# A change to a kernel

A Trainium2 kernel in raw Bass. Each change is traced through the code before it is run; then its result is given, and at the end why.

## The inputs

The reference program's inputs, by name, type and shape:

~~~text
L0_attn_x: float32 [4, 512, 128]
L0_attn_W_in: float32 [128, 512]
L0_attn_conv_w: float32 [256, 1, 4]
L0_attn_conv_b: float32 [256]
L0_attn_W_x: float32 [256, 40]
L0_attn_W_dt: float32 [8, 256]
L0_attn_b_dt: float32 [256]
L0_attn_A_log: float32 [256, 16]
L0_attn_D: float32 [256]
L0_attn_W_out: float32 [256, 128]
L0_ffn_gate_w: float32 [128, 32]
L0_ffn_gate_bias: float32 [32]
L0_ffn_shared_gate_w: float32 [128, 256]
L0_ffn_shared_down_w: float32 [128, 128]
L0_ffn_expert_gate_w: float32 [32, 128, 128]
L0_ffn_expert_down_w: float32 [32, 64, 128]
L1_attn_wq: float32 [128, 128]
L1_attn_wk: float32 [128, 128]
L1_attn_wv: float32 [128, 128]
L1_attn_wo: float32 [128, 128]
L1_attn_Aq: float32 [128, 8]
L1_attn_Bq: float32 [8, 128]
L1_attn_Av: float32 [128, 8]
L1_attn_Bv: float32 [8, 128]
L1_ffn_w_gate: int32 [384, 128]
L1_ffn_w_up: int32 [384, 128]
L1_ffn_w_down: int32 [128, 384]
~~~

## The kernel

This version passes the check below. Parts that the changes do not touch are left out, as marked.

~~~python
# ... lines 1 to 4 stand in the diff
BF16 = mybir.dt.bfloat16
I32 = mybir.dt.int32
U32 = mybir.dt.uint32
ALU = mybir.AluOpType
ACT = mybir.ActivationFunctionType
AX_X = mybir.AxisListType.X
P = 128
BATCH, SEQ = 4, 512
TILES = BATCH * SEQ // P
TPB = SEQ // P
HALVES = 2
STATES = 16
TAPS = 4
PAD = TAPS - 1
DT_RANK = 8
BC = 2 * STATES
PARTS = 3
EXPERTS, TOPK, EH = 32, 4, 64
PAIRS = EXPERTS // 2
SHARED = PAIRS
EPS = 1e-5
# ... lines 26 to 32 stand in the diff
MASKED = -1e30
N_STORES = 6
SCALE = float(DH) ** -0.5
def prepare(nc, D, T, ctx):
    sb = lambda n, s, d=F32: ctx.enter_context(nc.sbuf_tensor(n, s, d))
    sem = lambda n: ctx.enter_context(nc.semaphore(n))
    bank = ctx.enter_context(nc.psum_tensor("bank0", [P, 8, 512], F32))
    XI, RES, BCB, Z = 0, 2, 5, 6
    TURN, LOGITS = 4, 5
    logits = bank[:, LOGITS, :]
# ... lines 43 to 53 left out
    scores = sb("scores", [P, TILES, EXPERTS])
# ... lines 55 to 68 left out
    LOW = PARTS * BC
# ... lines 70 to 80 left out
    xtm, xnP, combT, A = T["xtm"], T["xnP"], T["combT"], T["A"]
    uD, sres, delta, du, bc = T["u"], T["sres"], T["delta"], T["du"], T["bc"]
    x_in = [sem(f"x_in{g}") for g in range(BATCH)]
    ident_in, small_in, win_in, proj_in = sem("ident_in"), sem("small_in"), sem("win_in"), sem("proj_in")
    eps_set, pads_set, a_ready, a_neg, tap_ready = (sem(n) for n in ("eps_set", "pads_set", "a_ready", "a_neg", "tap_ready"))
    stat_done, aggr_done, std_done, rstd_done, xn_ready, turned, xnT_ready = (sem(n) for n in (
        "stat_done", "aggr_done", "std_done", "rstd_done", "xn_ready", "turned", "xnT_ready"))
    logits_ready, scores_ready, top_done, route, comb_parts, comb_turned, comb_ready = (sem(n) for n in (
        "logits_ready", "scores_ready", "top_done", "route", "comb_parts", "comb_turned", "comb_ready"))
    xi_ready, res_ready, u_ready, sres_ready, dt_low_ready, bc_ready, z_ready = (sem(n) for n in (
        "xi_ready", "res_ready", "u_ready", "sres_ready", "dt_low_ready", "bc_ready", "z_ready"))
    conv_step, conv_ready, conv0_ready, u0_ready = (sem(n) for n in ("conv_step", "conv_ready", "conv0_ready",
                                                                     "u0_ready"))
    bc_step, bc_parts, abs_done, expz_done, softlog_ready, zpos_done, delta_ready, du_ready, skip_ready = (
        sem(n) for n in ("bc_step", "bc_parts", "abs_done", "expz_done", "softlog_ready", "zpos_done",
# ... lines 96 to 104 left out
    def _(sp):
        def load_x(b):
            sp.dma_start(xtm[:, b * TPB:(b + 1) * TPB, :], x_dram[b]).then_inc(x_in[b], 16)
        load_x(0)
        sp.dma_start(T["ident"][:], D["ident"]).then_inc(ident_in, 16)
        load_x(1)
        sp.dma_start(W_in[:], D["W_in"]).then_inc(win_in, 16)
        sp.dma_start(taps[:], D["taps"]).then_inc(win_in, 16)
        load_x(2)
        load_x(3)
        for dst, name in proj:
            sp.dma_start(dst, D[name]).then_inc(proj_in, 16)
        for dst, src in T["expert_loads"]:
            sp.dma_start(dst, src).then_inc(T["experts_in"], 16)
        sp.wait_ge(T["experts_in"], 16 * len(T["expert_loads"]))
    @block.gpsimd
    def _(pool):
        nc.gpsimd.memset(eps[:], EPS).then_inc(eps_set, 1)
        nc.gpsimd.memset(xnP[:, :, 0:PAD], 0.0).then_inc(pads_set, 1)
        for dst, name in small:
            pool.dma_start(dst[:], D[name]).then_inc(small_in, 16)
# ... lines 126 to 137 left out
    def _(act):
# ... lines 139 to 163 left out
        def absolute(b):
            constant_wait(b)
            act.wait_ge(z_ready, b + 1)
            for k in range(HALVES):
                ins = nc.scalar.activation(delta[:, b, k, :], bank[:, Z + k, :], ACT.Abs, bias=b_dt[:, k:k + 1])
# ... lines 169 to 214 left out
    def _(dve):
# ... lines 216 to 222 left out
        def normalise(b):
            t = slice(b * TPB, (b + 1) * TPB)
            dve.wait_ge(std_done, b + 1)
            nc.vector.reciprocal(rstd[:, t], std[:, t]).then_inc(rstd_done, 1)
            dve.wait_ge(rstd_done, b + 1)
            for n in range(b * TPB, (b + 1) * TPB):
                last = nc.vector.tensor_scalar(xn[:, n, :], xtm[:, n, :], mean_var[:, n, 0:1], rstd[:, n:n + 1],
                                               ALU.subtract, ALU.mult)
            last.then_inc(xn_ready, 1)
        statistics(0)
        for b in range(BATCH):
# ... lines 234 to 236 left out
            if b == 0:
                dve.wait_ge(win_in, 32)
                for k in range(TAPS):
                    ins = nc.vector.tensor_tensor(W_tap[:, k, :], W_in[:, 0:P], taps[:, k, :], ALU.mult)
# ... lines 241 to 254 left out
        def split_rows(b):
            dve.wait_ge(bc_ready, b + 1)
            src = bank[0:PARTS * BC, BCB, :]
# ... lines 258 to 267 left out
        def positive(b):
            dve.wait_ge(abs_done, b + 1)
            for k in range(HALVES):
                ins = nc.vector.tensor_scalar(zpos[:, b, k, :], bank[:, Z + k, :], b_dt[:, k:k + 1], 0.0,
# ... lines 272 to 325 left out
        def finish(b):
            dve.wait_ge(softlog_ready, b + 1)
            nc.vector.tensor_tensor(delta[:, b], zpos[:, b], delta[:, b], ALU.add).then_inc(delta_ready, 1)
            if b % 2:
                dve.wait_ge(delta_ready, b + 1)
                nc.vector.tensor_tensor(du[:, b], delta[:, b], u[:, b], ALU.mult).then_inc(du_ready, 1)
# ... lines 332 to 344 left out
    def _(pe):
        def turn(b):
            pe.wait_ge(xn_ready, b + 1)
            for n in range(TPB):
                last = nc.tensor.transpose(bank[:, TURN + b, n * P:(n + 1) * P], xn[:, b * TPB + n, :], T["ident"][:])
            last.then_inc(turned, 1)
        def in_proj(b, first):
# ... lines 352 to 357 left out
            for tap in range(TAPS):
                mm = nc.tensor.matmul(bank[:, XI, :], W_tap[:, tap, :], xnP[:, b, tap:tap + SEQ],
# ... lines 360 to 363 left out
            for k in range(HALVES):
                mm = nc.tensor.matmul(bank[:, RES + k, :], W_in[:, (2 + k) * P:(3 + k) * P], xnP[:, b, PAD:],
                                      start=True, stop=True)
            mm.then_inc(res_ready, 1)
        def b_and_c(b, first):
# ... lines 369 to 371 left out
            for k in range(HALVES):
                mm = nc.tensor.matmul(bank[0:LOW + DT_RANK, BCB, :], W_x[:, k, :], u[:, b, k, :],
                                      start=(k == 0), stop=(k == 1))
            mm.then_inc(bc_ready, 1)
        def z(b):
# ... lines 377 to 379 left out
            for k in range(HALVES):
                mm = nc.tensor.matmul(bank[:, Z + k, :], W_dt[LOW:, k * P:(k + 1) * P], dt_low[LOW:, :],
# ... lines 382 to 394 left out
        for n in range(TILES):
            cols = slice(PAD + (n % TPB) * P, PAD + (n % TPB + 1) * P)
            last = nc.tensor.matmul(logits[:, n * EXPERTS:(n + 1) * EXPERTS], xnP[:, n // TPB, cols], gate_w[:],
# ... lines 398 to 407 left out
        def turn_weights(r):
            for n in range(ROUND):
                last = nc.tensor.transpose(comb_t[0:PARTS * EXPERTS, n * P:(n + 1) * P],
# ... lines 411 to 419 left out
def mix(nc, T, ctx):
    sb = lambda n, s, d=F32: ctx.enter_context(nc.sbuf_tensor(n, s, d))
    sem = lambda n: ctx.enter_context(nc.semaphore(n))
    bank = ctx.enter_context(nc.psum_tensor("bank1", [P, 8, 512], F32))
# ... lines 424 to 528 left out
    def _(act):
        def decay(b, i):
            for k in range(HALVES):
                ins = nc.scalar.activation(dA[:, i % 8, k, k:], delta[:, b, k, k:], ACT.Exp, scale=A[:, k, i:i + 1])
# ... lines 533 to 583 left out
    def _(dve):
# ... lines 585 to 588 left out
        with dve.Fori(0, BATCH) as b:
            def expert_hidden(i):
# ... lines 591 to 596 left out
                dst = hidden if i < SHARED else weighted
                nc.vector.tensor_tensor(dst[:, i % 2, :], silu_g[:, slot(i), :], bank[:, V_BANK, :],
                                        ALU.mult).then_inc(hidden_done, 1)
            for i in range(N):
# ... lines 601 to 607 left out
                nc.vector.tensor_tensor_scan(row(h[:, i % 2]), row(dA[:, i % 8]), row(dBu[:, i % 2]), 0.0,
                                             ALU.mult, ALU.add).then_inc(scan_done, 1)
# ... lines 610 to 618 left out
    def _(pool):
        nc.gpsimd.memset(hC[:, 1], 0.0).then_inc(added, 1)
        with pool.Fori(0, BATCH) as b:
            for i in range(N):
# ... lines 623 to 632 left out
                nc.gpsimd.tensor_tensor(acc[:, b], acc[:, b], hC[:, i % 2], ALU.add).then_inc(added, 1)
# ... lines 634 to 637 left out
def layer1_front(nc, D, T, ctx):
    sb = lambda n, s, d=F32: ctx.enter_context(nc.sbuf_tensor(n, s, d))
    sem = lambda n: ctx.enter_context(nc.semaphore(n))
    bank = ctx.enter_context(nc.psum_tensor("bank2", [P, 8, 512], F32))
    MAMBA, MIXED, XN, LORA = 1, (0, 5), (6, 7), 1
    X_BANK, ROT_BANK, VAL_BANK, HG_BANK, HV_BANK = 0, 1, 5, 6, 7
    xtm, ident, v_all = T["xtm"], T["ident"], T["v_all"]
    mixed = sb("mixed", [P, 2, SEQ])
    w_int = sb("w_int", [P, 3, HIDDEN], I32)
    w_ffn = sb("w_ffn", [P, 3, HIDDEN])
# ... lines 648 to 668 left out
    qk_parts = T["qk_parts"]
    w_in, masks_in, lora_ready, w_ready, eps_set, rows_set, w_cast = (sem(n) for n in (
        "w1_in", "masks_in", "lora_ready", "w_ready", "eps1_set", "rows_set", "w_cast"))
    mamba_ready, mixed_ready, mixed_turned, x1_ready = (sem(n) for n in (
        "mamba_ready", "mixed_ready", "mixed_turned", "x1_ready"))
    stat_done, aggr_done, std_done, rstd_done, xn_ready, turned, xnT_ready, now_ready = (sem(n) for n in (
        "stat1_done", "aggr1_done", "std1_done", "rstd1_done", "xn1_ready", "turned1", "xnT1_ready", "now_ready"))
    hg_ready, hv_ready, silu_ready, hid_done, down_ready, x2_done = (sem(n) for n in (
        "hg_ready", "hv_ready", "silu1_ready", "hid_done", "down_ready", "x2_done"))
    rot_ready, v_ready, v_kept, cos_done, sin_done, rot_done, hi_done, rest_done, mid_done, parts_ready = (
        sem(n) for n in ("rot_ready", "v1_ready", "v_kept", "cos_done", "sin_done", "rot_done", "hi_done",
# ... lines 680 to 684 left out
    def batches(eng, body):
        with eng.Fori(0, BATCH - 1) as b:
# ... lines 687 to 689 left out
    def _(sp):
        for dst, name in ((lora_a[:, 0, :], "Aq_t"), (lora_a[:, 1, :], "Av_t"),
                          (lora_b[:, 0, :], "Bq"), (lora_b[:, 1, :], "Bv"), (w_q[:], "wq"), (w_k[:], "wk"),
                          (w_v[:], "wv"), (w_int[:], "w_ffn"), (cos[:], "cos"), (sin[:], "sin")):
            sp.dma_start(dst, D[name]).then_inc(w_in, 16)
        sp.dma_start(T["masks"][:], D["masks"]).then_inc(masks_in, 16)
        def store_parts(b, out):
            sp.wait_ge(parts_ready, b + 1)
            for c, n in ((0, 3), (3, 2), (5, 1)):
                dst = T["q_stack"][b, :, :, c:c + n, :].rearrange("h r c t -> (h r) c t")
                sp.dma_start(dst, qk_parts[:, b, 0, 0:n, :]).then_inc(out, 16)
            for c, part, n in ((0, 0, 3), (3, 1, 2), (5, 2, 1)):
                dst = T["k_stack"][b, :, :, c:c + n, :].rearrange("h r c t -> (h r) c t")
                src = qk_parts[:, b, 1, part:part + 1, :].to_broadcast([P, n, SEQ])
# ... lines 704 to 712 stand in the diff
    @block.gpsimd
    def _(pool):
        nc.gpsimd.memset(eps[:], EPS).then_inc(eps_set, 1)
# ... lines 716 to 723 stand in the diff
            pool.wait_ge(rows_set, 1)
            pool.wait_ge(cos_done, b + 1)
            pool.wait_ge(sin_done, b + 1)
            nc.gpsimd.tensor_tensor(rot_c[:], rot_c[:], rot_s[:], ALU.add).then_inc(rot_done, 1)
            if not last:
                pool.wait_ge(rows_set, 1)
                pool.wait_ge(v_ready, b + 1)
                nc.gpsimd.tensor_copy(xnT_now[:], xnT[:, nxt, :]).then_inc(now_ready, 1)
        batches(pool, body)
        pool.wait_ge(rot_done, BATCH)
    @block.scalar
    def _(act):
        for b in range(BATCH):
            t = slice(b * TPB, (b + 1) * TPB)
            act.wait_ge(aggr_done, (b + 1) * TPB)
# ... lines 739 to 741 left out
            if b == 0:
                act.wait_ge(w_in, 16 * n_w)
                for m in range(3):
                    ins = nc.scalar.activation(w_ffn[:, m, :], w_int[:, m, :], ACT.Copy, scale=QUANT)
                ins.then_inc(w_cast, 1)
            if b > 0:
                act.wait_ge(turned, b)
                nc.scalar.copy(xnT[:, b - 1, :], bank[:, XN[(b - 1) % 2], :]).then_inc(xnT_ready, 1)
        act.wait_ge(turned, BATCH)
        nc.scalar.copy(xnT[:, BATCH - 1, :], bank[:, XN[(BATCH - 1) % 2], :]).then_inc(xnT_ready, 1)
# ... lines 752 to 754 left out
        def body(b, nxt, last):
            silu(b, 1)
            silu(b, 2)
            act.wait_ge(rows_set, 1)
# ... lines 759 to 767 left out
    def _(dve):
        def layer_norm_input(b):
            dve.wait_ge(mixed_turned, b + 1)
            xs = xtm[:, b * TPB:(b + 1) * TPB, :]
            nc.vector.tensor_tensor(xs, xs, bank[:, MIXED[b % 2], :].rearrange("p (n c) -> p n c", c=P),
                                    ALU.add).then_inc(x1_ready, 1)
            dve.wait_ge(x1_ready, b + 1)
            for n in range(b * TPB, (b + 1) * TPB):
                nc.vector.bn_stats(stats[:, n, :], xtm[:, n, :]).then_inc(stat_done, 1)
# ... lines 777 to 779 left out
        def normalise(b):
            t = slice(b * TPB, (b + 1) * TPB)
            dve.wait_ge(std_done, b + 1)
            nc.vector.reciprocal(rstd[:, t], std[:, t]).then_inc(rstd_done, 1)
            dve.wait_ge(rstd_done, b + 1)
            for n in range(b * TPB, (b + 1) * TPB):
                ins = nc.vector.tensor_scalar(xn[:, n, :], xtm[:, n, :], mean_var[:, n, 0:1], rstd[:, n:n + 1],
                                              ALU.subtract, ALU.mult)
            ins.then_inc(xn_ready, 1)
        for b in range(BATCH):
# ... lines 790 to 792 left out
            nc.vector.tensor_tensor(mixed[:, b % 2, :], T["delta"][:, b, 0, :], bank[:, MAMBA + b, :],
                                    ALU.add).then_inc(mixed_ready, 1)
# ... lines 795 to 800 left out
        for w, k in ((w_q, 0), (w_v, 1)):
            nc.vector.scalar_tensor_tensor(out=w[:], in0=bank[:, LORA, k * P:(k + 1) * P], scalar=LORA_SCALE,
                                           in1=w[:], op0=ALU.mult, op1=ALU.add).then_inc(w_ready, 1)
# ... lines 804 to 818 left out
        def split(b):
            hi, mid, low = (qk_parts[:, b, :, m, :] for m in range(PARTS))
            dve.wait_ge(lora_ready, 1)
            dve.wait_ge(rot_done, b + 1)
            nc.vector.tensor_copy(hi, rot_c[:]).then_inc(hi_done, 1)
            dve.wait_ge(hi_done, b + 1)
            nc.vector.tensor_tensor(rot_s[:], rot_c[:], hi, ALU.subtract).then_inc(rest_done, 1)
            dve.wait_ge(lora_ready, 1)
            dve.wait_ge(rest_done, b + 1)
            nc.vector.tensor_copy(mid, rot_s[:]).then_inc(mid_done, 1)
            dve.wait_ge(mid_done, b + 1)
            nc.vector.tensor_tensor(low, rot_s[:], mid, ALU.subtract).then_inc(parts_ready, 1)
        def body(b, nxt, last):
# ... lines 832 to 842 left out
            nc.vector.tensor_tensor(xs, xs, bank[:, X_BANK, :].rearrange("p (n c) -> p n c", c=P),
                                    ALU.add).then_inc(x2_done, 1)
# ... lines 845 to 851 left out
    def _(pe):
        def mamba(b):
            for k in range(HALVES):
                mm = nc.tensor.matmul(bank[:, MAMBA + b, :], T["w_out"][:, k, :], T["u"][:, b, k, :],
                                      start=(k == 0), stop=(k == 1))
            mm.then_inc(mamba_ready, 1)
        def turn_mixed(b):
# ... lines 859 to 861 left out
            for n in range(TPB):
                mm = nc.tensor.transpose(bank[:, MIXED[b % 2], n * P:(n + 1) * P], mixed[:, b % 2, n * P:(n + 1) * P],
                                         ident[:])
            mm.then_inc(mixed_turned, 1)
        def turn_xn(b):
# ... lines 867 to 869 left out
            for n in range(TPB):
                mm = nc.tensor.transpose(bank[:, XN[b % 2], n * P:(n + 1) * P], xn[:, b * TPB + n, :], ident[:])
            mm.then_inc(turned, 1)
# ... lines 873 to 878 left out
        for k in range(2):
            mm = nc.tensor.matmul(bank[:, LORA, k * P:(k + 1) * P], lora_a[:, k, :], lora_b[:, k, :],
                                  start=True, stop=True)
        mm.then_inc(lora_ready, 1)
        def gate(b, m):
# ... lines 884 to 887 left out
            nc.tensor.matmul(bank[:, HG_BANK, :], w_ffn[:, 0, w], rhs, start=True, stop=True).then_inc(hg_ready, 1)
        def up(b, m):
# ... lines 890 to 893 left out
            nc.tensor.matmul(bank[:, HV_BANK, :], w_ffn[:, 1, w], rhs, start=True, stop=True).then_inc(hv_ready, 1)
        def rotated(b):
            for k, w in enumerate((w_q, w_k, w_qs, w_ks)):
                mm = nc.tensor.matmul(bank[:, ROT_BANK + k, :], w[:], xnT[:, b, :], start=True, stop=True)
            mm.then_inc(rot_ready, 1)
        def body(b, nxt, last):
# ... lines 900 to 903 left out
            for n in range(TPB):
                mm = nc.tensor.matmul(bank[:, VAL_BANK, n * P:(n + 1) * P], xnT_now[:, n * P:(n + 1) * P], w_v[:],
                                      start=True, stop=True)
            mm.then_inc(v_ready, 1)
# ... lines 908 to 913 left out
            for n in range(TPB):
                for m in range(C):
                    mm = nc.tensor.matmul(bank[:, X_BANK, n * P:(n + 1) * P], hid[:, m, n * P:(n + 1) * P],
                                          w_ffn[:, 2, m * P:(m + 1) * P], start=(m == 0), stop=(m == C - 1))
            mm.then_inc(down_ready, 1)
            if not last:
# ... lines 920 to 923 left out
        turn_xn(1)
        pe.wait_ge(w_ready, 6)
        pe.wait_ge(xnT_ready, 1)
        pe.wait_ge(mixed_ready, BATCH)
        rotated(0)
        turn_xn(2)
        turn_xn(3)
        pe.wait_ge(w_cast, 1)
        pe.wait_ge(xnT_ready, BATCH)
# ... lines 933 to 944 stand in the diff
    bank = ctx.enter_context(nc.psum_tensor("bank3", [P, 8, 512], F32))
# ... lines 946 to 963 stand in the diff
    attT = sb("attT", [P, SEQ])
    result = sb("result", [P, NQ, P])
    stack_in = T["stack_in"]
    m_in = [sem(f"m_in{k}") for k in range(2)]
    s1_ready, max_done, neg_step, neg_ready, m_turned, neg_t_ready = (sem(n) for n in (
# ... lines 969 to 1232 stand in the diff
        def tensors(stack, table):
            for name, (shape, dt) in table.items():
                T[name] = stack.enter_context(nc.sbuf_tensor(name, shape, dt))
        tensors(ctx, {
            "xtm": ([P, TILES, P], F32), "ident": ([P, P], F32), "identb": ([P, P], BF16),
            "u": ([P, BATCH, HALVES, SEQ], F32), "delta": ([P, BATCH, HALVES, SEQ], F32),
            "w_out": ([P, HALVES, P], F32)})
        T["experts_in"] = ctx.enter_context(nc.semaphore("experts_in"))
        with ExitStack() as layer0:
            loaded = {
                "sel_bc": ([PARTS * BC, BC, P], BF16), "sel_pair": ([PARTS * EXPERTS, PAIRS, P], BF16),
                "gate_g": ([P, PAIRS, P], F32), "gate_v": ([P, PAIRS, P], F32), "down": ([P, PAIRS, P], F32),
                "shared_gate": ([P, 2 * P], F32), "shared_down": ([P, P], F32)}
            tensors(layer0, loaded)
            tensors(layer0, {
                "xnP": ([P, BATCH, PAD + SEQ], F32), "combT": ([PARTS * EXPERTS, BATCH * SEQ], BF16),
                "A": ([P, HALVES, STATES], F32), "sres": ([P, BATCH, HALVES, SEQ], F32),
                "du": ([P, BATCH, HALVES, SEQ], F32), "bc": ([PARTS * BC, BATCH, SEQ], BF16)})
            T["expert_loads"] = [(T[name][:], D[name]) for name in loaded] + [(T["w_out"][:], D["W_out"])]
            with ExitStack() as stage:
                prepare(nc, D, T, stage)
            with ExitStack() as stage:
                mix(nc, T, stage)
# ... lines 1256 to 1263 stand in the diff
            T["stack_in"] = [layer1.enter_context(nc.semaphore(f"stack_in{g}")) for g in range(GROUPS)]
            with ExitStack() as stage:
                layer1_front(nc, D, T, stage)
            with ExitStack() as stage:
                attention(nc, D, T, out, stage)
def kernel(**inputs):
    import ml_dtypes
    import numpy as np
    import concourse.bacc as bacc
    from concourse import mybir as mb
    from concourse.bass_utils import run_bass_kernel_spmd
    I = {k: np.asarray(v) for k, v in inputs.items()}
# ... lines 1276 to 1278 left out
    ident = np.eye(P, dtype=np.float32)
    sel_bc = np.zeros((PARTS, BC, BC, P), np.float32)
    sel_pair = np.zeros((PARTS, EXPERTS, PAIRS, 2, EH), np.float32)
    for r in range(BC):
        sel_bc[:, r, r, :] = 1
    for e in range(EXPERTS):
        sel_pair[:, e, e // 2, e % 2, :] = 1
    w_x = halves(I["L0_attn_W_x"])
    gate = I["L0_ffn_expert_gate_w"].transpose(1, 0, 2)
    theta = (np.arange(SEQ, dtype=np.float32)[:, None]
             / np.float32(10000.0) ** (np.arange(0, DH, 2, dtype=np.float32) / DH)[None, :])
    spread = lambda t: np.tile(np.repeat(t.T, 2, axis=0), (HEADS, 1))
    sign = np.tile(np.array([-1, 1], np.float32), P // 2)[:, None]
    later = np.triu(np.full((P, P), MASKED, np.float32), k=1)
    ffn = np.stack([I["L1_ffn_w_gate"].T, I["L1_ffn_w_up"].T,
# ... lines 1294 to 1300 stand in the diff
        "taps": np.broadcast_to(I["L0_attn_conv_w"][0:P, 0, :].T[None], (P, TAPS, P)),
        "conv_b": halves(I["L0_attn_conv_b"]), "tap_columns": I["L0_attn_conv_w"][P:, 0, :],
        "W_x": np.concatenate([w_x[:, :, DT_RANK:]] * PARTS + [w_x[:, :, 0:DT_RANK]], axis=2), "W_dt": I["L0_attn_W_dt"],
        "b_dt": halves(I["L0_attn_b_dt"]), "a_log": halves(I["L0_attn_A_log"]), "D": halves(I["L0_attn_D"]),
        "W_out": halves(I["L0_attn_W_out"]), "gate_w": I["L0_ffn_gate_w"],
        "gate_bias": np.broadcast_to(I["L0_ffn_gate_bias"][None, :], (P, EXPERTS)),
        "gate_v": gate[:, :, 0:EH].reshape(P, PAIRS, P), "gate_g": gate[:, :, EH:].reshape(P, PAIRS, P),
        "down": I["L0_ffn_expert_down_w"].reshape(PAIRS, P, P).swapaxes(0, 1),
        "shared_gate": I["L0_ffn_shared_gate_w"], "shared_down": I["L0_ffn_shared_down_w"],
        "ident": ident, "identb": ident.astype(bf16), "sel_bc": sel_bc.reshape(PARTS * BC, BC, P).astype(bf16),
        "sel_pair": sel_pair.reshape(PARTS * EXPERTS, PAIRS, P).astype(bf16),
        "iota": np.broadcast_to(np.arange(EXPERTS, dtype=np.float32)[None, :], (P, EXPERTS)),
    }
    nc = bacc.Bacc("TRN2", target_bir_lowering=False, num_devices=1)
    feed, D = {}, {}
    for name, a in arrays.items():
        a = np.ascontiguousarray(a)
        feed["in_" + name] = a
        D[name] = nc.dram_tensor("in_" + name, a.shape, mb.dt.from_np(a.dtype), kind="ExternalInput").ap()
    out = nc.dram_tensor("out_0", (BATCH, SEQ, P), mb.dt.float32, kind="ExternalOutput").ap()
# ... lines 1321 to 1323 left out
~~~

## The check

Each version is built for the chip and then run in the instruction-level simulator with its race detector on. The run must end, and the outputs must be finite and agree with the reference within bounds. A version can fail by a data race, a semaphore race, a deadlock, NaN or inf, wrong values, a read of memory that it has not written, or a refusal by the build. The simulator fills memory that was never written with NaN and refuses most reads of bytes that still belong to an earlier tile. The race detector takes semaphore waits and drains, with what follows from them, as order. Queue order serves between TensorE's matmuls and transposes, except in the row-tile case below; on another engine it does not order a compute instruction's write after an earlier compute instruction's read, whatever the distance. It also counts as data races, when nothing orders them, two engines on one PSUM bank and 32-partition quadrant, reads included; two matmuls from different row tiles of one tiling mode into one bank and quadrant; and two Pool instructions in which different Q7 cores both read or both write the same 16 partitions, the cores being counted from each operand's start partition. A wait on an engine's compute instruction covers its earlier compute instructions. Most reads of SBUF or PSUM bytes last written under another tensor's name are refused, padding included.

## Change 1, to the kernel above

~~~diff
--- before.py
+++ after.py
@@ -1,4 +1,5 @@
 from contextlib import ExitStack
+import numpy as np
 import concourse.bass as bass
 from concourse import mybir
 F32 = mybir.dt.float32
@@ -26,7 +27,9 @@
 HEADS, DH = 16, 8
 GROUPS, GH = 4, 4
 COMBOS = 6
-QROWS = COMBOS * DH
+QK0 = 32
+QK1 = QK0 + COMBOS * DH
+ONES_PAIR = float(np.array([0x3F803F80], np.uint32).view(np.float32)[0])
 HIDDEN, HID_CHUNKS = 384, 3
 LORA_R, LORA_SCALE = 8, 32.0 / 8.0
 QUANT = 1.0 / 127.0
@@ -704,9 +707,9 @@
                 sp.dma_start(dst, src).then_inc(out, 16)
         store_parts(0, parts_out[0])
         sp.wait_ge(parts_out[0], 16 * N_STORES)
-        sp.wait_ge(rows_set, 4)
+        sp.wait_ge(rows_set, 5)
         for g in range(3):
-            load_stack(sp, T, 0, g)
+            load_stack(sp, T, g)
         with sp.Fori(1, BATCH) as b:
             store_parts(b, parts_out[1])
         sp.wait_ge(masks_in, 16)
@@ -716,8 +719,13 @@
         nc.gpsimd.memset(T["v_aug"][:], 0.0).then_inc(rows_set, 1)
         pool.wait_ge(rows_set, 1)
         nc.gpsimd.memset(T["v_aug"][:, :, :, :, DH:DH + 1], 1.0).then_inc(rows_set, 1)
-        nc.gpsimd.memset(T["q_rows"][:], 1.0).then_inc(rows_set, 1)
-        nc.gpsimd.memset(T["k_rows"][:], 1.0).then_inc(rows_set, 1)
+        pool.wait_ge(rows_set, 2)
+        nc.gpsimd.memset(T["q_rows"][0:QK0].bitcast(F32), 0.0).then_inc(rows_set, 1)
+        pool.wait_ge(rows_set, 3)
+        nc.gpsimd.memset(T["k_rows"][0:QK0].bitcast(F32), 0.0).then_inc(rows_set, 1)
+        pool.wait_ge(rows_set, 4)
+        nc.gpsimd.memset(T["k_rows"][64:96].bitcast(F32), ONES_PAIR).then_inc(rows_set, 1)
+        pool.wait_ge(rows_set, 5)
         pool.wait_ge(xnT_ready, BATCH)
         nc.gpsimd.tensor_copy(xnT_now[:], xnT[:, 0, :]).then_inc(now_ready, 1)
         def body(b, nxt, last):
@@ -933,12 +941,12 @@
         gate(0, 0)
         up(0, 0)
         batches(pe, body)
-def load_stack(sp, T, b, g):
-    for par in range(2):
-        for rows, name in ((T["q_rows"], "q_stack"), (T["k_rows"], "k_stack")):
-            src = T[name][b].rearrange("h r c t -> h (r c) t")
-            src = src[GH * g + par:GH * (g + 1):2].rearrange("h r t -> r h t")
-            sp.dma_start(rows[64 * par:64 * par + QROWS, g, :, :], src).then_inc(T["stack_in"][g], 16)
+def load_stack(sp, T, t):
+    b, g = t // GROUPS, t % GROUPS
+    for rows, name in ((T["q_rows"], "q_stack"), (T["k_rows"], "k_stack")):
+        src = T[name][b].rearrange("h r c t -> h (r c) t")
+        src = src[GH * g:GH * (g + 1)].rearrange("h r t -> r h t")
+        sp.dma_start(rows[QK0:QK1, g, :, :], src).then_inc(T["stack_in"][g], 16)
 def attention(nc, D, T, out, ctx):
     sb = lambda n, s, d=F32: ctx.enter_context(nc.sbuf_tensor(n, s, d))
     sem = lambda n: ctx.enter_context(nc.semaphore(n))
@@ -946,18 +954,18 @@
     S1, S2, AV_BANK, M_BANK, T_BANK = 0, 2, 5, 6, 7
     xtm, ident, identb = T["xtm"], T["ident"], T["identb"]
     q_rows, k_rows, v_aug, v_all = T["q_rows"], T["k_rows"], T["v_aug"], T["v_all"]
-    mask_qk, mask_kq = T["masks"][:, 0, :], T["masks"][:, 1, :]
+    masks = T["masks"]
     NQ = TPB
     PCOLS = sum(SEQ - j * P for j in range(NQ))
     first = [sum(SEQ - i * P for i in range(j)) for j in range(NQ + 1)]
-    PAIR = GH // 2
+    G, H, NT = GROUPS, HEADS, BATCH * GROUPS
     w_o = sb("w_o", [P, P])
-    rowmax = sb("rowmax", [P, NQ, 2, PAIR])
-    negmax = sb("negmax", [P, NQ, 2, PAIR])
-    negrest = sb("negrest", [P, NQ, 2, PAIR])
-    neg_parts = sb("neg_parts", [P, 2, NQ, 2, PARTS, PAIR], BF16)
-    neg_t = sb("neg_t", [2 * PARTS * PAIR, 2, SEQ], BF16)
-    probs = sb("probs", [P, 2, PCOLS])
+    rowmax = sb("rowmax", [P, NQ, GH])
+    negmax = sb("negmax", [P, NQ, GH])
+    negrest = sb("negrest", [P, NQ, GH])
+    neg_parts = sb("neg_parts", [P, 2, NQ, PARTS, GH], BF16)
+    neg_t = sb("neg_t", [PARTS * GH, 2, SEQ], BF16)
+    probs = sb("probs", [P, 2, GH, PCOLS])
     avT = sb("avT", [P, SEQ])
     inv_sum = sb("inv_sum", [P, NQ, GH])
     att = sb("att", [P, NQ, P])
@@ -969,264 +977,280 @@
         "s1_ready", "max_done", "neg_step", "neg_ready", "m_turned", "neg_t_ready"))
     v_set, s2a_ready, s2b_ready, p_a, p_b, av_done, avT_ready, av_turned, inv_done, att_done = (sem(n) for n in (
         "v_set", "s2a_ready", "s2b_ready", "p_a", "p_b", "av_done", "avT_ready", "av_turned", "inv_done", "att_done"))
-    att_turned, attT_ready, o_ready, result_ready, result_out = (sem(n) for n in (
-        "att_turned", "attT_ready", "o_ready", "result_ready", "result_out"))
-    chunks = ([(i, heads) for i in (0, 1) for heads in ((0, 2), (1, 3))]
-              + [(i, (hl,)) for i in (2, 3) for hl in range(GH)])
+    wo_in, att_turned, attT_ready, o_ready, result_ready, result_out = (sem(n) for n in (
+        "wo_in", "att_turned", "attT_ready", "o_ready", "result_ready", "result_out"))
+    chunks = ([(0, (0, 1, 2, 3)), (1, (0, 1)), (1, (2, 3))] + [(i, (hl,)) for i in (2, 3) for hl in range(GH)])
     NCH = len(chunks)
-    PER_SLOT = NCH // GH
-    G, H = GROUPS, HEADS
     out_dram = out.rearrange("b (n p) c -> b p n c", p=P)
     block = ctx.enter_context(nc.Block())
-    def stages(eng, stage):
-        stage(0, 0, True, False)
-        with eng.Fori(0, BATCH - 1) as b:
-            for g in range(1, G + 1):
-                stage(b, g, True, False)
-        for g in range(1, G + 1):
-            stage(BATCH - 1, g, g < G, True)
+    def batch_of(t):
+        return t // G if 0 <= t < NT and t % G == G - 1 else None
     @block.sync
     def _(sp):
-        sp.dma_start(w_o[:], D["wo"]).then_inc(result_out, 16)
-        def place_max(b, g):
-            sp.wait_ge(neg_t_ready, b * G + g + 1)
-            for par in range(2):
-                dst = q_rows[64 * par + QROWS:64 * par + QROWS + PARTS, g % G, :, :]
-                rows = slice(par * PARTS * PAIR, (par + 1) * PARTS * PAIR)
-                sp.dma_start(dst, neg_t[rows, g % 2, :]).then_inc(m_in[g % 2], 16)
-        def stage(b, g, run, last):
-            if not (last and g + 3 >= G):
-                if g > 0:
-                    sp.wait_ge(s2b_ready, b * H + g * GH)
-                load_stack(sp, T, b + (g + 3) // G, (g + 3) % G)
-            if not (last and g + 1 >= G):
-                place_max(b, g + 1)
-            if g == G:
-                sp.wait_ge(result_ready, b + 2)
-                sp.dma_start(out_dram[b], result[:]).then_inc(result_out, 16)
-        place_max(0, 0)
+        sp.dma_start(w_o[:], D["wo"]).then_inc(wo_in, 16)
+        def place_max(t):
+            sp.wait_ge(neg_t_ready, t + 1)
+            dst = q_rows[QK1:QK1 + PARTS, t % G, :, :]
+            sp.dma_start(dst, neg_t[:, t % 2, :]).then_inc(m_in[t % 2], 16)
+        def store(b):
+            sp.wait_ge(result_ready, b + 1)
+            sp.dma_start(out_dram[b], result[:]).then_inc(result_out, 16)
+        place_max(0)
         sp.wait_ge(T["parts_out"][1], 16 * N_STORES * (BATCH - 1))
-        stages(sp, stage)
-        sp.wait_ge(result_out, 16 + 16 * BATCH)
+        for s in range(NT + 2):
+            if 3 <= s + 3 < NT:
+                if s > 0:
+                    sp.wait_ge(s2b_ready, s * GH)
+                load_stack(sp, T, s + 3)
+            if s + 1 < NT:
+                place_max(s + 1)
+            if batch_of(s - 2) is not None:
+                store(batch_of(s - 2))
+        sp.wait_ge(result_out, 16 * BATCH)
     @block.gpsimd
     def _(pool):
-        def set_values(b, g):
+        for t in range(NT):
+            if t >= 2:
+                pool.wait_ge(av_done, t - 1)
+            b, g = t // G, t % G
             for hl in range(GH):
-                c = (GH * (g % G) + hl) * DH
-                ins = nc.gpsimd.tensor_copy(v_aug[:, g % 2, :, hl, 0:DH],
-                                            v_all[:, bass.ts(b + g // G, TPB), c:c + DH])
+                c = (GH * g + hl) * DH
+                ins = nc.gpsimd.tensor_copy(v_aug[:, t % 2, :, hl, 0:DH], v_all[:, b * TPB:(b + 1) * TPB, c:c + DH])
             ins.then_inc(v_set, 1)
-        def stage(b, g, run, last):
-            if last and g + 1 >= G:
-                return
-            if g > 0:
-                pool.wait_ge(av_done, b * H + g * GH)
-            set_values(b, g + 1)
-        set_values(0, 0)
-        stages(pool, stage)
-        pool.wait_ge(v_set, BATCH * G)
+        pool.wait_ge(v_set, NT)
     @block.tensor
     def _(pe):
-        def stack(t, g, hl, rows, cols):
-            lo = 64 * (hl % 2)
-            return t[lo:lo + rows, g % G, hl // 2, cols]
-        def max_chunk(b, g, n):
+        def max_chunk(t, n):
+            if t >= NT:
+                return
             if n == 0:
-                pe.wait_ge(stack_in[g % G], (b + g // G + 1) * 64)
+                pe.wait_ge(stack_in[t % G], 32 * (t // G + 1))
             i, heads = chunks[n]
-            done = g * NCH + n
-            if not isinstance(b, int) or b * G * NCH + done >= 2:
-                pe.wait_ge(max_done, b * (G * NCH) + done - 1)
-            width = (i + 1) * P
+            done = t * NCH + n
+            if done >= 2:
+                pe.wait_ge(max_done, done - 1)
+            width, k = (i + 1) * P, len(heads)
+            dst = bank[:, S1 + done % 2, 0:k * width]
             for s, hl in enumerate(heads):
-                dst = bank[:, S1 + done % 2, s * width:(s + 1) * width]
-                nc.tensor.matmul(dst, stack(q_rows, g, hl, QROWS, slice(i * P, (i + 1) * P)),
-                                 stack(k_rows, g, hl, QROWS, slice(0, width)), start=True, stop=False)
-                mm = nc.tensor.matmul(dst[:, i * P:], identb[:], mask_qk, start=False, stop=True)
-            mm.then_inc(s1_ready, 1)
-        def turn_max(b, g):
-            pe.wait_ge(neg_ready, b * G + g + 1)
-            if not isinstance(b, int) or b * G + g > 0:
-                pe.wait_ge(neg_t_ready, b * G + g)
+                nc.tensor.matmul(dst[:, s * width:(s + 1) * width], q_rows[0:QK1, t % G, hl, i * P:(i + 1) * P],
+                                 k_rows[0:QK1, t % G, hl, 0:width], start=(s == 0), stop=False)
+            nc.tensor.matmul(dst.rearrange("p (h k) -> p h k", k=width)[:, :, i * P:], identb[:], masks[:, 0:k, :],
+                             start=False, stop=True).then_inc(s1_ready, 1)
+        def turn_max(t):
+            if t >= NT:
+                return
+            pe.wait_ge(neg_ready, t + 1)
+            if t > 0:
+                pe.wait_ge(neg_t_ready, t)
+            if t > G and t % G == 2:
+                pe.wait_ge(attT_ready, t // G)
             for i in range(NQ):
-                src = neg_parts[:, g % 2, i].rearrange("p a j h -> p (a j h)")
-                mm = nc.tensor.matmul(bank[0:2 * PARTS * PAIR, M_BANK, i * P:(i + 1) * P], src, identb[:],
+                src = neg_parts[:, t % 2, i].rearrange("p j h -> p (j h)")
+                mm = nc.tensor.matmul(bank[0:PARTS * GH, M_BANK, i * P:(i + 1) * P], src, identb[:],
                                       start=True, stop=True)
             mm.then_inc(m_turned, 1)
-        def scores(b, g, hl, half):
-            h = g * GH + hl
+        def scores(t, hl, half):
+            if t >= NT:
+                return
+            h = t * GH + hl
             if hl == 0 and half == 0:
-                pe.wait_ge(m_in[g % 2], b * (16 * G) + 32 * (g // 2 + 1))
-            if not isinstance(b, int) or b * H + h > 0:
-                pe.wait_ge((p_a, p_b)[half], b * H + h)
+                pe.wait_ge(m_in[t % 2], 16 * (t // 2 + 1))
+            if h > 0:
+                pe.wait_ge((p_a, p_b)[half], h)
             for j in (2 * half, 2 * half + 1):
                 width = SEQ - j * P
                 at = 2 * P if j == 3 else 0
                 dst = bank[:, S2 + min(j, 2), at:at + width]
-                nc.tensor.matmul(dst, stack(k_rows, g, hl, QROWS + PARTS, slice(j * P, (j + 1) * P)),
-                                 stack(q_rows, g, hl, QROWS + PARTS, slice(j * P, SEQ)), start=True, stop=False)
-                mm = nc.tensor.matmul(dst[:, 0:P], identb[:], mask_kq, start=False, stop=True)
+                nc.tensor.matmul(dst, k_rows[0:QK1 + PARTS, t % G, hl, j * P:(j + 1) * P],
+                                 q_rows[0:QK1 + PARTS, t % G, hl, j * P:SEQ], start=(j < 3), stop=False)
+                if half == 0:
+                    mm = nc.tensor.matmul(dst[:, 0:P], identb[:], masks[:, GH, :], start=False, stop=True)
+            if half == 1:
+                dst = bank[:, S2 + 2, 0:4 * P].rearrange("p (j q) -> p j q", q=2 * P)[:, :, 0:P]
+                mm = nc.tensor.matmul(dst, identb[:], masks[:, GH:GH + 2, :], start=False, stop=True)
             mm.then_inc((s2a_ready, s2b_ready)[half], 1)
-        def values(b, g, hl, tiles):
-            h = g * GH + hl
+        def values(t, tiles):
+            if not 0 <= t < NT:
+                return
             if tiles[0] == 0:
-                if hl == 0:
-                    pe.wait_ge(v_set, b * G + g + 1)
-                    if g > 0:
-                        pe.wait_ge(avT_ready, b * G + g)
-                pe.wait_ge(p_b, b * H + h + 1)
+                pe.wait_ge(v_set, t + 1)
+                if t > 0:
+                    pe.wait_ge(avT_ready, t)
+                pe.wait_ge(p_b, (t + 1) * GH)
             for j in tiles:
-                mm = nc.tensor.matmul(bank[32 * hl:32 * hl + 32, AV_BANK, j * P:SEQ], v_aug[:, g % 2, j, hl, :],
-                                      probs[:, h % 2, first[j]:first[j + 1]], start=(j == 0), stop=(j == NQ - 1))
+                for hl in range(GH):
+                    mm = nc.tensor.matmul(bank[32 * hl:32 * hl + 32, AV_BANK, j * P:SEQ], v_aug[:, t % 2, j, hl, :],
+                                          probs[:, t % 2, hl, first[j]:first[j + 1]],
+                                          start=(j == 0), stop=(j == NQ - 1))
             if tiles[-1] == NQ - 1:
                 mm.then_inc(av_done, 1)
-        def turn_values(b, g):
-            pe.wait_ge(avT_ready, b * G + g + 1)
-            if g > 0:
-                pe.wait_ge(att_done, b * G + g)
-            else:
-                pe.wait_ge(result_ready, b + 1)
+        def turn_values(t):
+            if not 0 <= t < NT:
+                return
+            pe.wait_ge(avT_ready, t + 1)
+            if t > 0:
+                pe.wait_ge(att_done, t)
+            if t >= G and t % G == 0:
+                pe.wait_ge(result_ready, t // G)
             for n in range(NQ):
                 mm = nc.tensor.transpose(bank[:, T_BANK, n * P:(n + 1) * P], avT[:, n * P:(n + 1) * P], ident[:])
             mm.then_inc(av_turned, 1)
         def turn_att(b):
             pe.wait_ge(att_done, b * G + G)
+            pe.wait_ge(neg_t_ready, min((b + 1) * G + 2, NT))
             for n in range(NQ):
                 mm = nc.tensor.transpose(bank[:, M_BANK, n * P:(n + 1) * P], att[:, n, :], ident[:])
             mm.then_inc(att_turned, 1)
         def project(b):
-            pe.wait_ge(result_out, 16)
             pe.wait_ge(attT_ready, b + 1)
             for n in range(NQ):
                 mm = nc.tensor.matmul(bank[:, T_BANK, n * P:(n + 1) * P], attT[:, n * P:(n + 1) * P], w_o[:],
                                       start=True, stop=True)
             mm.then_inc(o_ready, 1)
-        def stage(b, g, run, last):
-            ahead = not (last and g + 2 >= G)
-            for hl in range(GH):
-                n = hl * PER_SLOT
-                if run:
-                    follow = (g, hl + 1) if hl + 1 < GH else (g + 1, 0)
-                    if last and follow[0] >= G:
-                        follow = None
-                    if follow:
-                        scores(b, *follow, 0)
-                    if ahead:
-                        max_chunk(b, g + 2, n)
-                    if follow:
-                        scores(b, *follow, 1)
-                    values(b, g, hl, (0,))
-                    if ahead:
-                        max_chunk(b, g + 2, n + 1)
-                    values(b, g, hl, (1, 2, 3))
-                    if ahead:
-                        max_chunk(b, g + 2, n + 2)
-                if hl == 0 and not (last and g + 1 >= G):
-                    turn_max(b, g + 1)
-                if hl == 1 and g > 0:
-                    turn_values(b, g - 1)
-                if hl == 2 and g == G:
-                    if not last:
-                        pe.wait_ge(neg_t_ready, b * G + g + 2)
-                    turn_att(b)
-                if hl == 3 and g == G:
-                    project(b)
-        for g in range(2):
+        for t in range(2):
             for n in range(NCH):
-                max_chunk(0, g, n)
-            if g == 0:
-                turn_max(0, 0)
-        scores(0, 0, 0, 0)
-        scores(0, 0, 0, 1)
-        stages(pe, stage)
+                max_chunk(t, n)
+        turn_max(0)
+        pe.wait_ge(wo_in, 16)
+        for s in range(NT + 2):
+            done = batch_of(s - 2)
+            max_chunk(s + 2, 0)
+            scores(s, 0, 0)
+            max_chunk(s + 2, 1)
+            scores(s, 0, 1)
+            values(s - 1, (0,))
+            max_chunk(s + 2, 2)
+            scores(s, 1, 0)
+            if done is not None:
+                turn_att(done)
+            max_chunk(s + 2, 3)
+            scores(s, 1, 1)
+            values(s - 1, (1,))
+            max_chunk(s + 2, 4)
+            turn_max(s + 1)
+            scores(s, 2, 0)
+            max_chunk(s + 2, 5)
+            scores(s, 2, 1)
+            values(s - 1, (2, 3))
+            max_chunk(s + 2, 6)
+            scores(s, 3, 0)
+            if done is not None:
+                project(done)
+            max_chunk(s + 2, 7)
+            scores(s, 3, 1)
+            max_chunk(s + 2, 8)
+            turn_values(s - 1)
+            max_chunk(s + 2, 9)
+            max_chunk(s + 2, 10)
     @block.scalar
     def _(act):
-        def keep_max(b, g):
-            act.wait_ge(m_turned, b * G + g + 1)
-            if not isinstance(b, int) or b * G + g >= 2:
-                act.wait_ge(m_in[g % 2], b * (16 * G) + 32 * (g // 2))
-            nc.scalar.copy(neg_t[:, g % 2, :], bank[0:2 * PARTS * PAIR, M_BANK, :]).then_inc(neg_t_ready, 1)
-        def exps(b, g, hl):
-            h = g * GH + hl
-            act.wait_ge(s2a_ready, b * H + h + 1)
-            if not isinstance(b, int) or b * H + h >= 2:
-                act.wait_ge(av_done, b * H + h - 1)
-            src = bank[:, S2:S2 + 2, :].rearrange("p a c -> p (a c)")[:, 0:first[2]]
-            nc.scalar.activation(probs[:, h % 2, 0:first[2]], src, ACT.Exp, scale=SCALE).then_inc(p_a, 1)
-            act.wait_ge(s2b_ready, b * H + h + 1)
-            nc.scalar.activation(probs[:, h % 2, first[2]:PCOLS], bank[:, S2 + 2, 0:PCOLS - first[2]],
-                                 ACT.Exp, scale=SCALE).then_inc(p_b, 1)
-        def stage(b, g, run, last):
-            for hl in range(GH):
-                if run:
-                    exps(b, g, hl)
-                if hl == 0 and g > 0:
-                    act.wait_ge(av_done, b * H + g * GH)
-                    if g > 1:
-                        act.wait_ge(av_turned, b * G + g - 1)
-                    nc.scalar.copy(avT[:], bank[:, AV_BANK, :]).then_inc(avT_ready, 1)
-                if hl == 1 and not (last and g + 1 >= G):
-                    keep_max(b, g + 1)
-                if hl == 3 and g == G:
-                    act.wait_ge(att_turned, b + 1)
-                    nc.scalar.copy(attT[:], bank[:, M_BANK, :]).then_inc(attT_ready, 1)
-        keep_max(0, 0)
-        stages(act, stage)
+        def keep_max(t):
+            if t >= NT:
+                return
+            act.wait_ge(m_turned, t + 1)
+            if t >= 2:
+                act.wait_ge(m_in[t % 2], 16 * (t // 2))
+            nc.scalar.copy(neg_t[:, t % 2, :], bank[0:PARTS * GH, M_BANK, :]).then_inc(neg_t_ready, 1)
+        def exps(t, hl, half):
+            if t >= NT:
+                return
+            h = t * GH + hl
+            if hl == 0 and half == 0 and t >= 2:
+                act.wait_ge(av_done, t - 1)
+            if half == 0:
+                act.wait_ge(s2a_ready, h + 1)
+                src = bank[:, S2:S2 + 2, :].rearrange("p a c -> p (a c)")[:, 0:first[2]]
+                nc.scalar.activation(probs[:, t % 2, hl, 0:first[2]], src, ACT.Exp, scale=SCALE).then_inc(p_a, 1)
+            else:
+                act.wait_ge(s2b_ready, h + 1)
+                nc.scalar.activation(probs[:, t % 2, hl, first[2]:PCOLS], bank[:, S2 + 2, 0:PCOLS - first[2]],
+                                     ACT.Exp, scale=SCALE).then_inc(p_b, 1)
+        def keep_values(t):
+            if not 0 <= t < NT:
+                return
+            act.wait_ge(av_done, t + 1)
+            if t > 0:
+                act.wait_ge(av_turned, t)
+            nc.scalar.copy(avT[:], bank[:, AV_BANK, :]).then_inc(avT_ready, 1)
+        keep_max(0)
+        for s in range(NT + 2):
+            done = batch_of(s - 2)
+            for hl in range(2):
+                exps(s, hl, 0)
+                exps(s, hl, 1)
+            if done is not None:
+                act.wait_ge(att_turned, done + 1)
+                nc.scalar.copy(attT[:], bank[:, M_BANK, :]).then_inc(attT_ready, 1)
+            keep_max(s + 1)
+            exps(s, 2, 0)
+            exps(s, 2, 1)
+            exps(s, 3, 0)
+            keep_values(s - 1)
+            exps(s, 3, 1)
     @block.vector
     def _(dve):
-        nc.vector.memset(result[:], 0.0).then_inc(result_ready, 1)
-        def reduce_chunk(b, g, n):
+        def reduce_chunk(t, n):
+            if t >= NT:
+                return
             i, heads = chunks[n]
-            done = g * NCH + n
-            dve.wait_ge(s1_ready, b * (G * NCH) + done + 1)
+            done = t * NCH + n
+            dve.wait_ge(s1_ready, done + 1)
             width = (i + 1) * P
             src = bank[:, S1 + done % 2, 0:len(heads) * width].rearrange("p (h k) -> p h k", k=width)
-            dst = rowmax[:, i, heads[0] % 2, heads[0] // 2:heads[-1] // 2 + 1]
-            nc.vector.reduce_max(dst, src, AX_X).then_inc(max_done, 1)
-        def split_max(b, g):
-            dve.wait_ge(max_done, b * (G * NCH) + (g + 1) * NCH)
-            s = 4 * g
+            nc.vector.reduce_max(rowmax[:, i, heads[0]:heads[-1] + 1], src, AX_X).then_inc(max_done, 1)
+        def split_max(t):
+            if t >= NT:
+                return
+            dve.wait_ge(max_done, (t + 1) * NCH)
             nc.vector.tensor_scalar(negmax[:], rowmax[:], -1.0, None, ALU.mult).then_inc(neg_step, 1)
-            dve.wait_ge(neg_step, b * (4 * G) + s + 1)
-            if not isinstance(b, int) or b * G + g >= 2:
-                dve.wait_ge(m_turned, b * G + g - 1)
-            hi, mid, low = (neg_parts[:, g % 2, :, :, j, :] for j in range(PARTS))
+            dve.wait_ge(neg_step, 4 * t + 1)
+            if t >= 2:
+                dve.wait_ge(m_turned, t - 1)
+            hi, mid, low = (neg_parts[:, t % 2, :, j, :] for j in range(PARTS))
             nc.vector.tensor_copy(hi, negmax[:]).then_inc(neg_step, 1)
-            dve.wait_ge(neg_step, b * (4 * G) + s + 2)
+            dve.wait_ge(neg_step, 4 * t + 2)
             nc.vector.tensor_tensor(negrest[:], negmax[:], hi, ALU.subtract).then_inc(neg_step, 1)
-            dve.wait_ge(neg_step, b * (4 * G) + s + 3)
+            dve.wait_ge(neg_step, 4 * t + 3)
             nc.vector.tensor_copy(mid, negrest[:]).then_inc(neg_step, 1)
-            dve.wait_ge(neg_step, b * (4 * G) + s + 4)
+            dve.wait_ge(neg_step, 4 * t + 4)
             nc.vector.tensor_tensor(low, negrest[:], mid, ALU.subtract).then_inc(neg_ready, 1)
-        def normalise(b, g):
-            dve.wait_ge(av_turned, b * G + g + 1)
+        def normalise(t):
+            if not 0 <= t < NT:
+                return
+            g = t % G
+            dve.wait_ge(av_turned, t + 1)
             src = bank[:, T_BANK, :].rearrange("p (n h d) -> p n h d", n=NQ, h=GH)
             nc.vector.reciprocal(inv_sum[:], src[:, :, :, DH]).then_inc(inv_done, 1)
-            dve.wait_ge(inv_done, b * G + g + 1)
+            dve.wait_ge(inv_done, t + 1)
+            if g == 0 and t > 0:
+                dve.wait_ge(att_turned, t // G)
             dst = att[:, :, g * GH * DH:(g + 1) * GH * DH].rearrange("p n (h d) -> p n h d", h=GH)
             nc.vector.tensor_tensor(dst, src[:, :, :, 0:DH], inv_sum[:].unsqueeze(3).to_broadcast([P, NQ, GH, DH]),
                                     ALU.mult).then_inc(att_done, 1)
-        def stage(b, g, run, last):
-            ahead = not (last and g + 2 >= G)
+        def finish(b):
+            dve.wait_ge(o_ready, b + 1)
+            if b > 0:
+                dve.wait_ge(result_out, 16 * b)
+            nc.vector.tensor_tensor(result[:], xtm[:, b * TPB:(b + 1) * TPB, :],
+                                    bank[:, T_BANK, :].rearrange("p (n c) -> p n c", c=P),
+                                    ALU.add).then_inc(result_ready, 1)
+        for t in range(2):
             for n in range(NCH):
-                if ahead:
-                    reduce_chunk(b, g + 2, n)
-                if n == 2 * PER_SLOT - 1 and g > 0:
-                    normalise(b, g - 1)
-            if ahead:
-                split_max(b, g + 2)
-            if g == G:
-                dve.wait_ge(o_ready, b + 1)
-                dve.wait_ge(result_out, b * 16 + 16)
-                nc.vector.tensor_tensor(result[:], xtm[:, bass.ts(b, TPB), :],
-                                        bank[:, T_BANK, :].rearrange("p (n c) -> p n c", c=P),
-                                        ALU.add).then_inc(result_ready, 1)
-        for g in range(2):
-            for n in range(NCH):
-                reduce_chunk(0, g, n)
-            split_max(0, g)
-        stages(dve, stage)
-        dve.wait_ge(result_ready, BATCH + 1)
+                reduce_chunk(t, n)
+            split_max(t)
+        for s in range(NT + 2):
+            done = batch_of(s - 2)
+            reduce_chunk(s + 2, 0)
+            reduce_chunk(s + 2, 1)
+            normalise(s - 2)
+            for n in range(2, 8):
+                reduce_chunk(s + 2, n)
+            if done is not None:
+                finish(done)
+            for n in range(8, NCH):
+                reduce_chunk(s + 2, n)
+            split_max(s + 2)
+        dve.wait_ge(result_ready, BATCH)
 def program(nc, D, out):
     with ExitStack() as ctx:
         T = {}
@@ -1256,8 +1280,8 @@
         with ExitStack() as layer1:
             tensors(layer1, {
                 "v_all": ([P, TILES, P], F32), "v_aug": ([P, 2, TPB, GH, 32], F32),
-                "q_rows": ([P, GROUPS, GH // 2, SEQ], BF16), "k_rows": ([P, GROUPS, GH // 2, SEQ], BF16),
-                "masks": ([P, 2, P], BF16), "qk_parts": ([P, BATCH, 2, PARTS, SEQ], BF16)})
+                "q_rows": ([P, GROUPS, GH, SEQ], BF16), "k_rows": ([P, GROUPS, GH, SEQ], BF16),
+                "masks": ([P, GH + 2, P], BF16), "qk_parts": ([P, BATCH, 2, PARTS, SEQ], BF16)})
             for name in ("q_stack", "k_stack"):
                 T[name] = nc.dram_tensor(name, (BATCH, HEADS, DH, COMBOS, SEQ), BF16, kind="Internal").ap()
             T["parts_out"] = [layer1.enter_context(nc.semaphore(f"parts_out{k}")) for k in range(2)]
@@ -1294,7 +1318,7 @@
                     I["L1_ffn_w_down"].T.reshape(HID_CHUNKS, P, P).swapaxes(0, 1).reshape(P, HIDDEN)], axis=1)
     arrays = {
         "cos": spread(np.cos(theta)), "sin": spread(np.sin(theta)) * sign,
-        "masks": np.stack([later, later.T], axis=1).astype(bf16), "w_ffn": ffn,
+        "masks": np.stack([later] * GH + [later.T] * 2, axis=1).astype(bf16), "w_ffn": ffn,
         "Aq_t": I["L1_attn_Aq"].T, "Av_t": I["L1_attn_Av"].T, "Bq": I["L1_attn_Bq"], "Bv": I["L1_attn_Bv"],
         "wq": I["L1_attn_wq"], "wk": I["L1_attn_wk"], "wv": I["L1_attn_wv"], "wo": I["L1_attn_wo"],
         "x": I["L0_attn_x"], "W_in": I["L0_attn_W_in"],
~~~

### Trace

1. Hunks in order.
- Constants: `QROWS` gives way to `QK0`=32, `QK1`=80, and `ONES_PAIR` packs two bf16 ones.
- layer1_front, SP: waits `rows_set` 5; `load_stack(sp, T, g)`.
- layer1_front, Pool: four waits, three bitcast memsets on `q_rows` and `k_rows`.
- `load_stack`: two DMAs on `stack_in`, rows 32:80, all four heads.
- attention buffers: `rowmax`, `negmax`, `negrest`, `neg_parts`, `probs` reshaped; semaphore `wo_in`; 11 chunks.
- All five engines: Fori stages become Python loops over `NT`=16 and 18 steps; banks 0,1 (S1), 2-4 (S2), 5 (AV), 6 (M), 7 (T).
- Allocation: `q_rows` and `k_rows` [P,4,4,512] bf16, `masks` [P,6,P], host array alike.

2. Does every row read have a writer? `rows_set` counts v_aug 1, ones column 2, q zero rows 3, k zero rows 4, k rows 64:96 5. SP waits 5 before loading rows 32:80, so the ones on rows 64:79 are overwritten and rows 80:95 keep 1.0. 0x3F803F80 as fp32 is exactly two bf16 1.0 patterns. Scores read 0:83: zeros, 48 product rows, three max rows; max chunks read 0:80. All heads and slots are covered by the memsets. The memsets start at partitions 0, 0 and 64, each ordered by a wait. Rows 80:83 of q come from `place_max`. Closed.

3. Slot reuse. At s, SP waits `s2b_ready, s * GH`, then loads t=s+3 into slot (s-1)%4. That value means scores(s-1) is finished, and its earlier max chunks with it. s=0 loads slot 3, not loaded before; the last load is at s=12, value 48. `place_max(s+1)` replaces rows 80:83 last read by scores(s-3), already covered; at s=14, place_max(15) needs scores(11), covered by 48. `stack_in[t % G]` receives 32 per load, and PE waits `32 * (t // G + 1)`: t=0 gives 32, t=15 gives 128. Batches above 0 read DRAM after `parts_out[1]`.

4. Is the max transposition laid out right? `p (j h)` gives 12 rows, j-major; `q_rows[80:83, slot]` is [3,4,512], the same element order, with the same kind of collapsed source as the passing copy. `m_in` gains 16 each: t=0 waits 16, t=2 waits 32, t=15 waits 128. `keep_max(t)` waits `16 * (t // 2)` before rewriting that half of `neg_t`, so two copies on one semaphore never overlap.

5. Accumulation in S1. The first head has start, the others not. The Trainium skill's PSUM page says the first matmul clears bits over the whole 2 KiB bank in the quadrants written, and a matmul without the flag overwrites where bits are clear. Chunk 0: four heads of 128 columns, then one mask matmul of 512 columns. Chunk 1: two heads of 256, mask at [:, :, 128:256], 256 columns. Chunk 10: one head, 512, mask on the last 128. All heads' outputs fill 128 partitions, so the quadrants are equal. Bank `done % 2` waits `max_done, done - 1`: chunk 2 waits 1, chunk 11 (t=1, n=0) waits 10. That is the reader of the same bank.

6. S2 half 1. j=2 starts bank 4 at columns 0:256; j=3 writes 256:384 without start, onto cleared bits. The mask view with q=256 gives columns 0:128 and 256:384, rhs `masks[:, 4:6, :]`, both `later.T`. ACT reads 0:384, since PCOLS 1280 less 896 is 384. Half 0 starts banks 2 and 3 separately. PE waits `p_a` or `p_b` at h before each rewrite. All these contractions start at partition 0 with 80, 83 or 128 rows, so different row tiles do not meet in a bank.

7. Values. `probs[:, t % 2]` is rewritten by `exps(t)` after `av_done` t-1, which is values(t-2). Four heads write four quadrants of bank 5, start at j=0 per quadrant, then accumulate; intervening matmuls go to other banks. `avT_ready` t protects bank 5; `p_b` (t+1)*4 covers all exps. Pool rewrites `v_aug[t%2]` after `av_done` t-1. For t=15: av_done 14, v_set 16.

8. Could bank 6 collide? turn_att(b) runs at s=4b+5 and waits neg_t_ready 4b+6, the copy of turn_max(4b+5). The next turn_max there is t=4b+6, which waits `attT_ready` b+1: t=6 waits 1, t=10 waits 2, t=14 waits 3. For b=3 the min gives 16. Order holds on every use.

9. Bank 7: turn_values(t) waits att_done t. project(b) follows turn_att's att_done 4b+4. turn_values(4b+4) at the end of step 4b+5 waits result_ready b+1. `att` columns are rewritten at t=4 only after att_turned 1. `inv_sum` rewriting follows av_turned, itself after att_done. `attT` is rewritten after a later PE transpose, which covers project. The memset of `result` is gone; finish writes it before each store and waits result_out 16*b.

10. DVE splits: `neg_step` goes 4t+1 to 4t+4. `rowmax` is read before the 4t+1 wait, ahead of new reductions. `negrest` of t+1 is written after the wait for hi(t+1), which covers low(t). `neg_parts` half reuse waits m_turned t-1.

11. Deadlock, step s=5. PE issues chunks 7.0 to 7.2, then turn_att(0); DVE has reduced chunks 0 and 1 and runs normalise(3), needing av_turned 4 from PE step 4. ACT has done keep_max(5) in step 4. exps(5,1,1) needs scores after turn_att, then attT; project follows; DVE finish comes after reduce 7, whose chunk PE issues after project; turn_values(4) waits result_ready 1 after chunk 8. SP waits on store(0) with load 7 issued at step 4, so PE lacks nothing. At s=0, turn_max(1) precedes ACT's keep_max(1). At s=16 and 17, guards skip; keep_values(15), normalise(15), project(3) remain in order. No cycle appears.

12. Space. Visible attention total: about 111 KiB of longer-lived tensors and 51 KiB of stage tensors (`probs` 40), well below 208. layer1_front grows by 17 KiB; its full list is left out, but the visible sizes leave wide room.

13. The riskiest new access is the unstarted j=3 write in bank 4, closed by `start=(j < 3)`, which makes j=2 clear that bank; next is turn_max(6) on bank 6, closed by the attT_ready wait. What stays open is only the fp32 bitcast on memset. No fault was met, so a pass is forecast.

Verdict before the run: it passes the check (chance of passing: 84 in 100).

### Result

The version passed the check. It also gave the right result on a Trainium2 chip.

## Why change 1 passed

A near version failed with a data race:

~~~text
RaceCondition: Serialization hazard (Pool instruction with Q7 core 4 writing SBUF partitions 64-79 then Pool instruction with Q7 core 0 writing SBUF partitions 64-79): the earlier instruction is Pool instruction #157 and engine Pool is only synchronized with Pool instructions through #156 when the current instruction issues; two Q7 cores both reading, or both writing, the same 16 SBUF partitions at the same time can corrupt data and hang the Pool engine (seen on trn2 hardware). Make the Pool engine wait for the earlier instruction's completion before it issues the current one.
Earlier instruction:
[cut]
~~~

From that version to this one:

~~~diff
--- before.py
+++ after.py
@@ -1,3 +1,4 @@
 from contextlib import ExitStack
+import numpy as np
 import concourse.bass as bass
 from concourse import mybir
@@ -29,4 +30,5 @@
 QK0 = 32
 QK1 = QK0 + COMBOS * DH
+ONES_PAIR = float(np.array([0x3F803F80], np.uint32).view(np.float32)[0])
 HIDDEN, HID_CHUNKS = 384, 3
 LORA_R, LORA_SCALE = 8, 32.0 / 8.0
@@ -718,7 +720,11 @@
         pool.wait_ge(rows_set, 1)
         nc.gpsimd.memset(T["v_aug"][:, :, :, :, DH:DH + 1], 1.0).then_inc(rows_set, 1)
-        nc.gpsimd.memset(T["q_rows"][0:QK0], 0.0).then_inc(rows_set, 1)
-        nc.gpsimd.memset(T["k_rows"][0:QK0], 0.0).then_inc(rows_set, 1)
-        nc.gpsimd.memset(T["k_rows"][64:96], 1.0).then_inc(rows_set, 1)
+        pool.wait_ge(rows_set, 2)
+        nc.gpsimd.memset(T["q_rows"][0:QK0].bitcast(F32), 0.0).then_inc(rows_set, 1)
+        pool.wait_ge(rows_set, 3)
+        nc.gpsimd.memset(T["k_rows"][0:QK0].bitcast(F32), 0.0).then_inc(rows_set, 1)
+        pool.wait_ge(rows_set, 4)
+        nc.gpsimd.memset(T["k_rows"][64:96].bitcast(F32), ONES_PAIR).then_inc(rows_set, 1)
+        pool.wait_ge(rows_set, 5)
         pool.wait_ge(xnT_ready, BATCH)
         nc.gpsimd.tensor_copy(xnT_now[:], xnT[:, 0, :]).then_inc(now_ready, 1)
~~~

The place that could most easily have broken is the run of Pool memsets over row ranges in the prologue. The message states the rule: two Pool instructions in which different Q7 cores write the same 16 partitions must be separated by a wait for the earlier one. By the settled counting, cores go from the operand's start partition.

`T["v_aug"][...]` starts at 0, so core 4 writes partitions 64-79. `T["k_rows"][64:96]` starts at 64, so core 0 writes 64-79. The message names exactly that pair of cores and partitions. The earlier instruction, #157, must be the ones-column memset of `v_aug`: `pool.wait_ge(rows_set, 1)` already covers the zero memset, and the two row memsets between stop at partition 32. It is the last full-height write before the row memsets in the near version.

The near version has no wait between that memset and the three row memsets. This version puts `pool.wait_ge(rows_set, 2)`, `3` and `4` before the three row memsets, so the ones column is finished before `k_rows[64:96]` is written. `pool.wait_ge(rows_set, 5)` orders that write before the later full-height `tensor_copy(xnT_now[:], ...)`, where core 4 takes 64-79 again.

The bitcast and `ONES_PAIR` change how many elements are written, not which cores; they do not bear on the race. That the waits alone would suffice without the bitcast is not run.

The trace in hindsight. The forecast was right. Step 2 held the deciding lines, "start at partitions 0, 0 and 64, each ordered by a wait", yet used them as writer order and never named the Q7 cores that share 64-79; the message supplies that reason.

Step 13's "turn_max(6) on bank 6, closed by the attT_ready wait" stands, but neither it nor the j=3 write is where the near version broke. Its doubt about the fp32 bitcast on memset is settled by the pass and the chip run.

Step 6's "PE waits `p_a` or `p_b` at h before each rewrite" holds for h above 0. Step 12 rests on a list partly left out.

To carry over. When Pool instructions with different start partitions write overlapping rows, count the Q7 cores from each operand's start and look for a completion wait between them, even when the tensors differ.
